# A change to a kernel

A Trainium2 kernel in Tile for eight cores. Each change is traced through the code before it is run; then its result is given, and at the end why.

## The inputs

From the reference program:

~~~python
kernel_name = 'mk_macaron_d1_jaxref_r8_110c62'
~~~

The reference program's inputs, by name, type and shape, before any split over the cores:

~~~text
L0_attn_hidden_states: bfloat16 [1, 2048, 128]
L0_attn_Wq: bfloat16 [128, 128]
L0_attn_Wk: bfloat16 [128, 128]
L0_attn_Wv: bfloat16 [128, 128]
L0_attn_Wg: bfloat16 [128, 128]
L0_attn_Wo: bfloat16 [128, 128]
L0_attn_sk_w1: bfloat16 [128, 16]
L0_attn_sk_w2: bfloat16 [16, 256]
L0_attn_sk_b2: bfloat16 [256]
L0_attn_sv_w1: bfloat16 [128, 16]
L0_attn_sv_w2: bfloat16 [16, 256]
L0_attn_sv_b2: bfloat16 [256]
L0_attn_gnorm_w: bfloat16 [32]
L0_ffn_shared_gate: bfloat16 [256, 128]
L0_ffn_shared_up: bfloat16 [256, 128]
L0_ffn_shared_down: bfloat16 [128, 256]
L0_ffn_gate_w: bfloat16 [8, 128, 256]
L0_ffn_up_w: bfloat16 [8, 128, 256]
L0_ffn_down_w: bfloat16 [8, 256, 128]
L0_ffn_router_w: bfloat16 [8, 128]
L0_ffn_routing_bias: bfloat16 [8]
~~~

## The kernel

This version passes the check below. Parts that the changes do not touch are left out, as marked.

~~~python
import ml_dtypes
import numpy as np
import concourse.bass as bass
from concourse import mybir
F32 = mybir.dt.float32
F32R = mybir.dt.float32r
BF16 = mybir.dt.bfloat16
F16 = mybir.dt.float16
ALU = mybir.AluOpType
ACT = mybir.ActivationFunctionType
AX = mybir.AxisListType
NCORES = 8
T = 256
D = 128
NE = 9
SH = 8
GROUPS = [list(range(8))]
KCOS, KSIN, QCOS, QSIN, B4, B2, ONES, TAB_N = 0, 64, 128, 384, 640, 644, 646, 774
BLK, B4T, CTAB_N = 0, 128, 256
def input_shard_spec():
    return {"L0_attn_hidden_states": (None, ("core_a", "core_b", "hbm"), None)}
def _table():
    half = 16
    inv = (1.0 / 10000.0 ** (np.arange(half, dtype=np.float32) / half)).astype(np.float32)
    tab = np.zeros((NCORES, 128, TAB_N), np.float32)
    p = np.arange(128)
    for r in range(NCORES):
# ... lines 28 to 34 left out
        scale = np.float32(32 ** -0.5)
        tab[r, :, QCOS:QCOS + T] = np.tile(c.T, (4, 1)) * scale
        tab[r, :, QSIN:QSIN + T] = np.tile(s.T, (4, 1)) * scale
# ... lines 38 to 40 left out
    return tab
def _const():
    tab = np.zeros((128, CTAB_N), np.float32)
    p = np.arange(128)
    tab[:, BLK:BLK + 128] = ((p[:, None] // 32) == (p[None, :] // 32)) / 32.0
    tab[:4, B4T:B4T + 128] = np.arange(4)[:, None] == (p[None, :] // 32)
    return tab
def _prefix():
    pre = np.zeros((NCORES, 8, 16, 6, 128), np.float32)
    for r in range(NCORES):
        for p in range(16):
            for g in range(2):
                for h in range(4):
                    pre[r, :r, p, g, 32 * h + 16 * g + p] = 1.0
            for g in range(4):
                for j in range(2):
                    pre[r, :r, p, 2 + g, 64 * j + 16 * g + p] = 1.0
    return pre.reshape(NCORES, 128, 768)
def _select():
    sel = np.zeros((16, 8, 128), np.float32)
    for k in range(16):
        sel[k, k % 8] = 0.5
    return sel.astype(ml_dtypes.bfloat16)
def kernel(tc, ins, outs):
# ... lines 65 to 74 left out
    ):
        def single(shape, dt, name):
            return cp.tile(shape, dt, name=name)
        def bank(name, shape=(128, 512), dt=F32):
            return pm.tile(list(shape), dt, name=name, tag="mm")
        def mm(o, l, r, start=True, stop=True, **kw):
            return nc.tensor.matmul(o, lhsT=l, rhs=r, start=start, stop=stop, skip_group_check=True, **kw)
        E = mybir.EngineType
        by_hand = {E.PE, E.DVE, E.Activation, E.Pool}
# ... lines 84 to 108 left out
        ident = single([128, 128], F32, "ident")
# ... lines 110 to 112 left out
        nc.gpsimd.affine_select(out=ident[:], in_=ident[:], compare_op=ALU.not_equal, fill=1.0,
                                            base=0, pattern=[[-1, 128]], channel_multiplier=1)
        nc.gpsimd.memset(nhalf[:], -0.5)
        busy_w = single([128, 512], BF16, "busy_w")
        nc.vector.memset(busy_w[:], 0.0)
        def busy(n):
            ps = bank("busy")
            for _ in range(n):
                mm(ps[:], busy_w[:, 0:128], busy_w[:])
        busy(8)
        ident_bf = single([128, 128], BF16, "ident_bf")
        ident_h = single([128, 128], F16, "ident_h")
        ones = single([128, 128], F32, "ones")
        nc.vector.memset(ones[:], 1.0)
        ones_bf = single([128, 128], BF16, "ones_bf")
# ... lines 128 to 134 left out
        c32 = single([128, 1], F32, "c32")
        nc.vector.memset(c32[:], 32.0)
        c64 = single([128, 1], F32, "c64")
        nc.vector.memset(c64[:], 64.0)
        xT0 = wp.tile([128, T], F32R, name="xT0", tag="xr")
        x320 = wp.tile([128, T], F32, name="x320", tag="x32")
        mv = single([128, 2, 2], F32, "mv")
        sts = [wp.tile([128, 6], F32, name=f"st{a}", tag="st") for a in range(2)]
# ... lines 143 to 160 left out
        halves = [slice(0, 128), slice(128, 256)]
# ... lines 162 to 165 left out
        for i, src in enumerate((sg_bf, su_bf)):
# ... lines 167 to 183 left out
        ps = bank("psd", (128, 2, 128), BF16)
# ... lines 185 to 192 left out
        startup.__exit__(None, None, None)
        def ffn(*args):
            with tc.manual_schedule(engines=by_hand):
                return ffn_body(*args)
        def ffn_body(xT, x32, res, tag, fill):
# ... lines 198 to 205 left out
            acc = pacc.tile([128, T], F32, name="acc" + tag, tag="acc")
            gs = {}
            def gates(e, act=True):
                g = gs[e] = bank(f"g{tag}{e}")
                for c in range(2):
                    mm(g[:, c * 256:c * 256 + 256], gate[:, e].rearrange("h (p c) -> h c p", c=2)[:, c], xT[:], start=(c == 0))
                if act:
                    silu(e)
            def silu(e):
                sgs[e] = wp.tile([128, 512], F32, name=f"sg{tag}{e}", tag="sg", bufs=NE)
                last["act"] = nc.scalar.activation(sgs[e][:], gs[e][:], ACT.Silu).ins
            def ups(e, split=False):
                u = bank(f"u{tag}{e}")
                for c in range(2):
                    mm(u[:, c * 256:c * 256 + 256], up[:, e].rearrange("h (p c) -> h c p", c=2)[:, c], xws[e][:], start=(c == 0))
                hhs[e] = wp.tile([128, 2, T], F32R, name=f"h{tag}{e}", tag="h", bufs=4)
                if split:
                    for c in range(2):
                        nc.vector.tensor_tensor(hhs[e][:, c], sgs[e][:, c * 256:c * 256 + 256], u[:, c * 256:c * 256 + 256], op=ALU.mult)
                else:
                    nc.vector.tensor_tensor(hhs[e][:].rearrange("p c t -> p (c t)"), sgs[e][:], u[:], op=ALU.mult)
            def downs(e, last_e=False):
                for c in range(2):
                    mm(acc[:], down[:, e, c], hhs[e][:, c], start=False, stop=(last_e and c == 1))
            p = wp.tile([128, 2, 8], F32, name="p" + tag, tag="rp")
            top = wp.tile([128, 2, 8], F32, name="top" + tag, tag="rtop")
            wm = wp.tile([128, 2, 8], F32, name="wm" + tag, tag="rwm")
            sm = wp.tile([128, 2], F32, name="sm" + tag, tag="rsm")
            w = wp.tile([128, 2, 8], F32, name="w" + tag, tag="rw")
            w16 = wp.tile([128, 2, 16], BF16, name="w16" + tag, tag="rw16")
            wT = wp.tile([16, T], BF16, name="wT" + tag, tag="wT")
# ... lines 237 to 263 left out
            def wb(pair):
                b = bank(f"wb{tag}{pair}", (128, 2, 256))
                for j in range(2):
                    mm(b[:, j], sel[:, 2 * pair + j], wT[:], start=(j == 0))
                if pair >= 1:
                    s = wp.tile([128, 2, 256], F32, name=f"wbs{tag}{pair}", tag="wbs", bufs=3)
                    nc.scalar.copy(s[:], b[:])
                    b = s
                wbs[2 * pair] = b[:, 0]
                wbs[2 * pair + 1] = b[:, 1]
            def xw(e):
                t = wp.tile([128, T], F32R, name=f"xw{tag}{e}", tag="xw", bufs=8)
                if e < 2:
                    nc.vector.tensor_tensor(t[:], xT[:].bitcast(F32), wbs[e], op=ALU.mult)
                else:
                    last["pool"] = nc.gpsimd.tensor_tensor(t[:], xT[:].bitcast(F32), wbs[e], op=ALU.mult).ins
                xws[e] = t
# ... lines 281 to 321 left out
        tab = single([128, TAB_N], F32, "tab")
# ... lines 323 to 328 left out
        w12 = single([128, 2, 256], F32R, "w12")
        wa = single([128, 4, D], F32R, "wa")
        wqs = single([128, D], F32R, "wqs")
        wog = single([128, D], F32R, "wog")
# ... lines 333 to 336 left out
        with tc.issue_after(last["pool"]):
# ... lines 338 to 354 left out
            nc.gpsimd.tensor_copy(mone[:], tab[0:8, ONES:ONES + 128])
            neg = single([128, 2, 128], BF16, "neg")
            for i in range(2):
                nc.gpsimd.tensor_scalar(neg[:, i], tri[:], 1.0, 1e30, ALU.subtract, ALU.mult)
            ctab_r = single([128, CTAB_N], F32R, "ctab_r")
            nc.gpsimd.tensor_copy(ctab_r[:], ctab[:])
            Hvf = [single([128, 2, 4, 32], F32R, f"Hvf{a}") for a in range(2)]
# ... lines 362 to 365 left out
        def layernorm(acc, tag, need32, fills):
            ar = single([128, T], F32R, "ar" + tag)
            nc.scalar.copy(ar[:], acc[:])
            fills[0]()
            mm(acc[:], nones_m[:], ar[:], start=False)
            fills[1]()
            sq = wp.tile([128, T], F32R, name="lsq" + tag, tag="lsq")
            nc.scalar.activation(sq[:], acc[:], ACT.Square)
            pvar = bank("pvar" + tag, (128, T))
            mm(pvar[:], ones_m[:], sq[:])
            fills[2]()
            rs = wp.tile([128, T], F32, name="rs" + tag, tag="rs")
            nc.scalar.activation(rs[:], pvar[:], ACT.Ln, bias=eps[:])
            last["act"] = nc.scalar.activation(rs[:], rs[:], ACT.Exp, scale=-0.5).ins
            x32 = None
            if need32:
                x32 = wp.tile([128, T], F32, name="x32" + tag, tag="x32")
                nc.vector.tensor_tensor(x32[:], acc[:], rs[:], op=ALU.mult)
            xr = wp.tile([128, T], F32R, name="xr" + tag, tag="xr")
            nc.vector.tensor_tensor(xr[:], acc[:], rs[:], op=ALU.mult)
            d = single([128, T], F32, "d" + tag)
            nc.vector.tensor_copy(d[:], acc[:])
            return d, xr, x32, ar
        psl = []
        def prep0():
            pw1 = bank("pw1", (16, 2, 128), BF16)
            for i in range(2):
                nc.tensor.transpose(pw1[:, i], w1_bf[:, i], ident_bf[:])
            nc.vector.tensor_copy(w1T[:], pw1[:])
            busy(1)
        def prep1():
            pw12 = bank("pw12", (128, 2, 256))
            for i in range(2):
                mm(pw12[:, i], w1T[:, i], w2_bf[:, i], start=(i == 0))
            nc.vector.tensor_copy(w12[:], pw12[:])
            busy(1)
        def prep2():
            for i in range(2):
                psl.append(bank(f"psl{i}", (128, 2, 256)))
                for a in range(2):
                    mm(psl[i][:, a], ones_bf[0:1, :], b2[:, i], start=(a == 0), stop=False)
            busy(3)
        with tc.manual_schedule(engines={E.PE}):
            y1T, xaT, _, ar1 = layernorm(acc1, "1", False, (prep0, prep1, prep2))
        xa = [xaT[:, halves[a]] for a in range(2)]
        for a in range(2):
            mm(psl[0][:, a], xa[a], w12[:, 0], start=False)
        pkv = bank("pkv", (128, 2, 2, D))
        for a in range(2):
            mm(pkv[:, a].rearrange("p j d -> p (j d)"), xa[a], wa[:, 0:2].rearrange("p j d -> p (j d)"), start=(a == 0))
        for a in range(2):
            mm(psl[1][:, a], xa[a], w12[:, 1], start=False)
        pq = bank("pq", (128, 2, T))
        mm(pq[:, 0], wa[:, 2], xaT[:])
        mm(pq[:, 1], wqs[:], xaT[:], start=False)
        pg = bank("pg", (128, T))
        mm(pg[:], wa[:, 3], xaT[:])
        wkv = [single([128, 2, 256], BF16, f"wkv{i}") for i in range(2)]
        ex = [single([128, 2, 256], F32, f"ex{i}") for i in range(2)]
        kr = single([128, 2, D], F16, "kr")
        v = single([128, 2, D], F16, "v")
        nc.vector.tensor_scalar(ex[0][:], psl[0][:], -32.0, 32.0, ALU.max, ALU.min)
        nc.scalar.activation(wkv[0][:], ex[0][:], ACT.Exp)
        kcos = tab[:, KCOS:KCOS + 64].rearrange("p (a d) -> p a d", a=2).unsqueeze(2)
        ksin = tab[:, KSIN:KSIN + 64].rearrange("p (a d) -> p a d", a=2).unsqueeze(2)
        src = pkv[:, :, 0].rearrange("p a (g d) -> p a g d", d=32)
        t1 = single([128, 2, 4, 32], F32, "t1")
        t2 = single([128, 2, 4, 32], F32, "t2")
        with tc.high_priority():
            nc.vector.tensor_tensor(t1[:], src, kcos.to_broadcast([128, 2, 4, 32]), op=ALU.mult)
            nc.vector.tensor_tensor(t2[:, :, :, 0:16], src[:, :, :, 16:32], ksin[:, :, :, 0:16].to_broadcast([128, 2, 4, 16]), op=ALU.mult)
            nc.vector.tensor_tensor(t2[:, :, :, 16:32], src[:, :, :, 0:16], ksin[:, :, :, 16:32].to_broadcast([128, 2, 4, 16]), op=ALU.mult)
            nc.vector.tensor_tensor(kr[:].rearrange("p a d -> p (a d)"), t1[:].rearrange("p a g d -> p (a g d)"),
                                    t2[:].rearrange("p a g d -> p (a g d)"), op=ALU.add)
        nc.scalar.activation(ex[1][:], psl[1][:], ACT.Relu, bias=c32[:])
        nc.scalar.activation(ex[1][:], ex[1][:], ACT.Relu, bias=c64[:], scale=-1.0)
        nc.scalar.activation(wkv[1][:], ex[1][:], ACT.Exp, bias=c32[:], scale=-1.0)
        nc.scalar.copy(v[:], pkv[:, :, 1])
        def key_states(dst, tiles):
            for h in range(4):
                for a in tiles:
                    mm(dst[32 * h:32 * h + 32, :], kr[:, a, 32 * h:32 * h + 32], wkv[0][:, a, 64 * h:64 * h + 64],
                       start=(a == 0), stop=(a == tiles[-1]), tile_position=(0, 32 * h))
        def value_states(dst, tiles):
            for h in range(4):
                c, j = divmod(h, 2)
                for a in tiles:
                    mm(dst[64 * j:64 * j + 64, 32 * c:32 + 32 * c], wkv[1][:, a, 64 * h:64 * h + 64], v[:, a, 32 * h:32 * h + 32],
                       start=(a == 0), stop=(a == tiles[-1]), tile_position=(0, 64 * j))
        def z_row(i):
            p = bank(f"pzr{i}", (1, 256))
            for a in range(2):
                mm(p[:], ones_bf[:, 0:1], wkv[i][:, a], start=(a == 0), stop=(a == 1))
            nc.scalar.copy(zrow[:, i * 256:i * 256 + 256], p[:])
        stk = single([128, 64], F32R, "stk")
        stv = single([128, 64], F32R, "stv")
        zrow = single([1, 512], F32R, "zrow")
        z_row(0)
        pstk = bank("pstk", (128, 64))
        key_states(pstk, (0, 1))
        nc.vector.tensor_copy(stk[:], pstk[:])
        pkT = bank("pkT", (128, T), F16)
        for a in range(2):
            nc.tensor.transpose(pkT[:, halves[a]], kr[:, a], ident_h[:])
        kT = single([128, T], F16, "kT")
        nc.scalar.copy(kT[:], pkT[:])
        tq = single([128, 2, T], F32, "tq")
        nc.vector.tensor_tensor(tq[:].rearrange("p i t -> p (i t)"), pq[:].rearrange("p i t -> p (i t)"),
                                tab[:, QCOS:QCOS + 2 * T], op=ALU.mult)
        qT = single([128, T], F16, "qT")
        qTr = single([128, T], F32R, "qTr")
        nc.vector.tensor_tensor(qT[:], tq[:, 0], tq[:, 1], op=ALU.add)
        nc.gpsimd.tensor_tensor(qTr[:], tq[:, 0], tq[:, 1], op=ALU.add)
        ST = single([128, 4, 2, 128], F16, "ST")
        for h in range(4):
            hs = slice(32 * h, 32 * h + 32)
            ps = bank(f"S{h}", (128, 2, 128))
            for a in range(2):
                mm(ps[:, a], kT[hs, halves[a]], qT[hs, halves[a]], start=(a == 0))
            nc.vector.tensor_tensor(ST[:, h], ps[:], tri[:].unsqueeze(1).to_broadcast([128, 2, 128]), op=ALU.mult)
        z_row(1)
        pstv = bank("pstv", (128, 64))
        value_states(pstv, (0, 1))
        nc.vector.tensor_copy(stv[:], pstv[:])
        every_k = single([128, 4, 2, 64], F32R, "every_k")
        every_v = single([128, 2, 4, 64], F32R, "every_v")
        zall = single([8, 512], F32R, "zall")
        with tc.collective(replica_groups=GROUPS, shared_outs=[every_k[:], every_v[:], zall[:]], sems=3) as cc:
            rk, rz_, rv = cc.sems
            pat = "R (q p) f -> S (R p) q f"
            nk = cc.remote_dma_broadcast_einops(every_k[:].rearrange("p h g m -> p (h g) m"), stk[:], remote_sem=rk,
                                                repeat=pat, sizes={"p": 16})
            nz = cc.remote_dma_broadcast_einops(zall[:], zrow[:], remote_sem=rz_, repeat="R p f -> S (R p) f")
            nv = cc.remote_dma_broadcast_einops(every_v[:].rearrange("p j g d -> p (j g) d"), stv[:], remote_sem=rv,
                                                repeat=pat, sizes={"p": 16})
            cc.wait_inc(rk, nk, acquire=[every_k[:]])
            cc.wait_inc(rz_, nz, acquire=[zall[:]])
            cc.wait_inc(rv, nv, acquire=[every_v[:]])
        pn = [bank(f"pn{a}", (128, 256)) for a in range(2)]
        for a in range(2):
            for h in range(4):
                mm(pn[a][:, h * 64:h * 64 + 64], ST[:, h, a], wkv[0][:, a, h * 64:h * 64 + 64], start=(h == 0), stop=False)
        pz = [bank(f"pz{i}", (128, 2, 256)) for i in range(2)]
        for i in range(2):
            mm(pz[i][:, 0], tri_bf[:], wkv[i][:, 0], start=True, stop=False)
            mm(pz[i][:, 1], ones_bf[:], wkv[i][:, 0], start=False, stop=False)
            mm(pz[i][:, 1], tri_bf[:], wkv[i][:, 1], start=False, stop=False)
        pst0 = bank("pst0", (128, 128))
        key_states(pst0[:, 0:64], (0,))
        value_states(pst0[:, 64:128], (0,))
        st0 = single([128, 128], F32, "st0")
        nc.scalar.copy(st0[:], pst0[:])
        b4 = tab[:, B4:B4 + 4].unsqueeze(2).to_broadcast([128, 4, 64])
        b2m = tab[:, B2:B2 + 2].unsqueeze(2).to_broadcast([128, 2, 32])
        Hk = [single([128, 4, 64], F32R, f"Hk{a}") for a in range(2)]
        Hk0 = single([128, 4, 64], F32, "Hk0s")
        Hv0 = single([128, 2, 2, 32], F32, "Hv0s")
        nc.gpsimd.tensor_tensor(Hk0[:], st0[:, 0:64].unsqueeze(1).to_broadcast([128, 4, 64]), b4, op=ALU.mult)
        gc = single([128, T], F32, "gc")
        sgt = single([128, T], F32, "sgt")
        nc.vector.tensor_scalar(gc[:], pg[:], -80.0, None, ALU.max)
        nc.scalar.activation(sgt[:], gc[:], ACT.Exp, scale=-1.0)
        nc.scalar.activation(sgt[:], sgt[:], ACT.Ln, bias=1.0)
        nc.scalar.activation(sgt[:], sgt[:], ACT.Exp, scale=-1.0)
        for c in range(2):
            nc.gpsimd.tensor_tensor(Hv0[:, c], st0[:, 64 + 32 * c:96 + 32 * c].unsqueeze(1).to_broadcast([128, 2, 32]), b2m, op=ALU.mult)
        nc.gpsimd.tensor_tensor(sgt[:], sgt[:], gc[:], op=ALU.mult)
        pwv = bank("pwv", (128, 2, T), BF16)
        for c in range(2):
            for a in range(2):
                nc.tensor.transpose(pwv[:, c, halves[a]], wkv[1][:, a, c * 128:c * 128 + 128], ident_bf[:])
        wvT = single([128, 2, T], BF16, "wvT")
        nc.scalar.copy(wvT[:], pwv[:])
        rz = [single([128, 2, 256], F32, f"rz{i}") for i in range(2)]
        with tc.high_priority():
# ... lines 541 to 544 left out
            nc.gpsimd.tensor_tensor(Hk[1][:], Hk[0][:].bitcast(F32), Hk0[:], op=ALU.add)
            for a in range(2):
                mm(pz[0][:, a], mone[:], zall[:, 0:256], start=False)
            nc.scalar.activation(rz[0][:], pz[0][:], ACT.Ln)
            rz_ins = nc.scalar.activation(rz[0][:], rz[0][:], ACT.Exp, scale=-1.0).ins
            for a in range(2):
                mm(pz[1][:, a], mone[:], zall[:, 256:512], start=False)
            with tc.issue_after(rz_ins):
                nc.scalar.activation(rz[1][:], pz[1][:], ACT.Ln)
                nc.scalar.activation(rz[1][:], rz[1][:], ACT.Exp, scale=-1.0)
            for a in range(2):
                mm(pn[a][:], qTr[:, halves[a]], Hk[a][:].rearrange("p h m -> p (h m)"), start=False)
        pv = bank("pv", (128, 2, 2, 32))
        for g in range(4):
            mm(pv[:].rearrange("p j c d -> p (j c d)"), pre_r[:, 2 + g], every_v[:, :, g], start=(g == 0), stop=(g == 3))
        lgt = [single([128, 4, 64], F32, f"lgt{a}") for a in range(2)]
        pp = [single([128, 4, 64], BF16, f"pp{a}") for a in range(2)]
        mx = single([128, 2, 4], F32, "mx")
        sm = single([128, 2, 4], F32, "sm")
        ppT = [single([128, 2, 128], BF16, f"ppT{a}") for a in range(2)]
        ppTr = [single([128, 2, 128], F32R, f"ppTr{a}") for a in range(2)]
        for a in range(2):
            nc.vector.tensor_tensor(lgt[a][:].rearrange("p h m -> p (h m)"), pn[a][:], rz[0][:, a], op=ALU.mult)
            nc.vector.tensor_reduce(mx[:, a], lgt[a][:], axis=AX.X, op=ALU.max)
            nc.vector.tensor_scalar(mx[:, a], mx[:, a], -1.0, None, ALU.mult)
            for h in range(4):
                nc.scalar.activation(lgt[a][:, h], lgt[a][:, h], ACT.Exp, bias=mx[:, a, h:h + 1], accum_out=sm[:, a, h:h + 1])
        for c in range(2):
            nc.vector.tensor_tensor(Hvf[0][:, c, 2 * c:2 * c + 2], pv[:].rearrange("p j c d -> p c j d")[:, c], b2m, op=ALU.mult)
            nc.gpsimd.tensor_tensor(Hvf[1][:, c, 2 * c:2 * c + 2], Hvf[0][:, c, 2 * c:2 * c + 2].bitcast(F32), Hv0[:, c], op=ALU.add)
        for a in range(2):
            nc.vector.tensor_tensor(pp[a][:].rearrange("p h m -> p (h m)"), lgt[a][:].rearrange("p h m -> p (h m)"), rz[1][:, a], op=ALU.mult)
            ppt = bank(f"ppt{a}", (128, 2, 128), BF16)
            for c in range(2):
                nc.tensor.transpose(ppt[:, c], pp[a][:, 2 * c:2 * c + 2].rearrange("p h m -> p (h m)"), ident_bf[:])
            nc.vector.tensor_copy(ppT[a][:], ppt[:])
            nc.gpsimd.tensor_copy(ppTr[a][:], ppT[a][:])
        epsm = single([128, 2, 4], F32, "epsm")
        nc.vector.scalar_tensor_tensor(epsm[:], sm[:], 1e-5, sm[:], ALU.mult, ALU.mult)
        pe = bank("pe", (4, T))
        for a in range(2):
            nc.tensor.transpose(pe[:, halves[a]], epsm[:, a], ident[:])
        epsT = single([4, T], F32R, "epsT")
        nc.scalar.copy(epsT[:], pe[:])
        acc2 = pacc.tile([128, T], F32, name="acc2", tag="acc")
        mm(acc2[:], ident[:], y1T[:], start=True, stop=False)
        for a in range(2):
            ps = [bank(f"A{a}{j}", (128, 2, 128)) for j in range(2)]
            AT = [wp.tile([128, 2, 128], F16, name=f"AT{a}{j}", tag=f"AT{j}") for j in range(2)]
            mm(ps[1][:], ident_bf[:], neg[:], stop=False)
            for c in range(2):
                for j in range(2):
                    ms = slice(64 * j, 64 * j + 64)
                    mm(ps[j][:, c], wvT[ms, c, halves[a]], ppT[a][ms, c], start=(j == 0 and c == 0))
            nc.vector.tensor_tensor(AT[0][:], ps[0][:], tri[:].unsqueeze(1).to_broadcast([128, 2, 128]), op=ALU.mult)
            nc.scalar.activation(AT[1][:], ps[1][:], ACT.Relu)
            po = bank(f"po{a}", (128, 128))
            for c in range(2):
                mm(po[:], Hvf[a][:, c].rearrange("p g d -> p (g d)"), ppTr[a][:, c], start=(c == 0), stop=False)
            for j in range(2):
                for c in range(2):
                    h = 2 * c + j
                    mm(po[32 * h:32 * h + 32, :], v[:, a, 32 * h:32 * h + 32], AT[j][:, c], start=False, tile_position=(0, 32 * h))
            sq = wp.tile([128, 128], F32R, name=f"sq{a}", tag="sq")
            nc.scalar.activation(sq[:], po[:], ACT.Square)
            pss = bank(f"pss{a}", (128, 128))
            mm(pss[:], ctab_r[0:4, B4T:B4T + 128], epsT[:, halves[a]], stop=False)
            mm(pss[:], ctab_r[:, BLK:BLK + 128], sq[:], start=False)
            og = wp.tile([128, 128], F32, name=f"og{a}", tag="og")
            nc.vector.tensor_tensor(og[:], po[:], sgt[:, halves[a]], op=ALU.mult)
            rr = wp.tile([128, 128], F32, name=f"rr{a}", tag="rr")
            nc.scalar.activation(rr[:], pss[:], ACT.Ln)
            nc.scalar.activation(rr[:], rr[:], ACT.Exp, scale=-0.5)
            oT = wp.tile([128, 128], F32R, name=f"oT{a}", tag="oT")
            nc.vector.tensor_tensor(oT[:], og[:], rr[:], op=ALU.mult)
            mm(acc2[:, halves[a]], wog[:], oT[:], start=False, stop=(a == 1))
        with tc.manual_schedule(engines={E.PE}):
# ... lines 622 to 634 left out
        with tc.collective(replica_groups=GROUPS, shared_outs=[alls[:]], sems=1) as cc:
            (recv2,) = cc.sems
            n = cc.remote_dma_broadcast_einops(alls[:], res[:].rearrange("p a d -> p (a d)"), remote_sem=recv2,
                                               repeat="R p f -> S p R f")
            cc.wait_inc(recv2, n, acquire=[alls[:]])
        nc.sync.dma_start(out[0].rearrange("(r a p) d -> p r a d", r=8, p=128),
                          alls[:].rearrange("p r (a d) -> p r a d", a=2))
~~~

## The check

Each version is built for the chip and then run in the instruction-level simulator with its race detector on. The run must end, and the outputs must be finite and agree with the reference within bounds. A version can fail by a data race, a semaphore race, a deadlock, NaN or inf, wrong values, a read of memory that it has not written, or a refusal by the build. The simulator fills memory that was never written with NaN and refuses most reads of bytes that still belong to an earlier tile. Tile gives a tile its slot at its first write; tiles of one tag take their slots in the order in which the code first writes them, while other ready work may be reordered; a deadlock over slots is found when the kernel is built.

## Change 1, to the kernel above

~~~diff
--- before.py
+++ after.py
@@ -15,6 +15,7 @@
 NE = 9
 SH = 8
 GROUPS = [list(range(8))]
+EXP_LO = float(np.exp(-32.0))
 KCOS, KSIN, QCOS, QSIN, B4, B2, ONES, TAB_N = 0, 64, 128, 384, 640, 644, 646, 774
 BLK, B4T, CTAB_N = 0, 128, 256
 def input_shard_spec():
@@ -354,8 +355,9 @@
             mone = single([8, 128], F32R, "mone")
             nc.gpsimd.tensor_copy(mone[:], tab[0:8, ONES:ONES + 128])
             neg = single([128, 2, 128], BF16, "neg")
-            for i in range(2):
-                nc.gpsimd.tensor_scalar(neg[:, i], tri[:], 1.0, 1e30, ALU.subtract, ALU.mult)
+            nc.gpsimd.memset(neg[:], 0.0)
+            nc.gpsimd.affine_select(out=neg[:], in_=neg[:], compare_op=ALU.is_ge, fill=-1e30,
+                                    base=0, pattern=[[0, 2], [1, 128]], channel_multiplier=-1)
             ctab_r = single([128, CTAB_N], F32R, "ctab_r")
             nc.gpsimd.tensor_copy(ctab_r[:], ctab[:])
             Hvf = [single([128, 2, 4, 32], F32R, f"Hvf{a}") for a in range(2)]
@@ -408,39 +410,41 @@
         with tc.manual_schedule(engines={E.PE}):
             y1T, xaT, _, ar1 = layernorm(acc1, "1", False, (prep0, prep1, prep2))
         xa = [xaT[:, halves[a]] for a in range(2)]
-        for a in range(2):
-            mm(psl[0][:, a], xa[a], w12[:, 0], start=False)
-        pkv = bank("pkv", (128, 2, 2, D))
-        for a in range(2):
-            mm(pkv[:, a].rearrange("p j d -> p (j d)"), xa[a], wa[:, 0:2].rearrange("p j d -> p (j d)"), start=(a == 0))
-        for a in range(2):
-            mm(psl[1][:, a], xa[a], w12[:, 1], start=False)
-        pq = bank("pq", (128, 2, T))
-        mm(pq[:, 0], wa[:, 2], xaT[:])
-        mm(pq[:, 1], wqs[:], xaT[:], start=False)
-        pg = bank("pg", (128, T))
-        mm(pg[:], wa[:, 3], xaT[:])
         wkv = [single([128, 2, 256], BF16, f"wkv{i}") for i in range(2)]
         ex = [single([128, 2, 256], F32, f"ex{i}") for i in range(2)]
         kr = single([128, 2, D], F16, "kr")
         v = single([128, 2, D], F16, "v")
-        nc.vector.tensor_scalar(ex[0][:], psl[0][:], -32.0, 32.0, ALU.max, ALU.min)
-        nc.scalar.activation(wkv[0][:], ex[0][:], ACT.Exp)
-        kcos = tab[:, KCOS:KCOS + 64].rearrange("p (a d) -> p a d", a=2).unsqueeze(2)
-        ksin = tab[:, KSIN:KSIN + 64].rearrange("p (a d) -> p a d", a=2).unsqueeze(2)
-        src = pkv[:, :, 0].rearrange("p a (g d) -> p a g d", d=32)
         t1 = single([128, 2, 4, 32], F32, "t1")
         t2 = single([128, 2, 4, 32], F32, "t2")
-        with tc.high_priority():
-            nc.vector.tensor_tensor(t1[:], src, kcos.to_broadcast([128, 2, 4, 32]), op=ALU.mult)
-            nc.vector.tensor_tensor(t2[:, :, :, 0:16], src[:, :, :, 16:32], ksin[:, :, :, 0:16].to_broadcast([128, 2, 4, 16]), op=ALU.mult)
-            nc.vector.tensor_tensor(t2[:, :, :, 16:32], src[:, :, :, 0:16], ksin[:, :, :, 16:32].to_broadcast([128, 2, 4, 16]), op=ALU.mult)
-            nc.vector.tensor_tensor(kr[:].rearrange("p a d -> p (a d)"), t1[:].rearrange("p a g d -> p (a g d)"),
-                                    t2[:].rearrange("p a g d -> p (a g d)"), op=ALU.add)
-        nc.scalar.activation(ex[1][:], psl[1][:], ACT.Relu, bias=c32[:])
-        nc.scalar.activation(ex[1][:], ex[1][:], ACT.Relu, bias=c64[:], scale=-1.0)
-        nc.scalar.activation(wkv[1][:], ex[1][:], ACT.Exp, bias=c32[:], scale=-1.0)
-        nc.scalar.copy(v[:], pkv[:, :, 1])
+        tq = single([128, 2, T], F32, "tq")
+        qT = single([128, T], F16, "qT")
+        qTr = single([128, T], F32R, "qTr")
+        kT = single([128, T], F16, "kT")
+        gc = single([128, T], F32, "gc")
+        sgt = single([128, T], F32, "sgt")
+        stk = single([128, 64], F32R, "stk")
+        stv = single([128, 64], F32R, "stv")
+        zrow = [single([1, 256], F32R, f"zrow{i}") for i in range(2)]
+        st0 = single([128, 128], F32, "st0")
+        ST = single([128, 4, 2, 128], F16, "ST")
+        rz = [single([128, 2, 256], F32, f"rz{i}") for i in range(2)]
+        every_k = single([128, 4, 2, 64], F32R, "every_k")
+        every_v = single([128, 2, 4, 64], F32R, "every_v")
+        zall = [single([8, 256], F32R, f"zall{i}") for i in range(2)]
+        b4 = tab[:, B4:B4 + 4].unsqueeze(2).to_broadcast([128, 4, 64])
+        b2m = tab[:, B2:B2 + 2].unsqueeze(2).to_broadcast([128, 2, 32])
+        Hk = [single([128, 4, 64], F32R, f"Hk{a}") for a in range(2)]
+        Hk0 = single([128, 4, 64], F32, "Hk0s")
+        Hv0 = single([128, 2, 2, 32], F32, "Hv0s")
+        lgt = [single([128, 4, 64], F32, f"lgt{a}") for a in range(2)]
+        pp = [single([128, 4, 64], BF16, f"pp{a}") for a in range(2)]
+        mx = single([128, 2, 4], F32, "mx")
+        sm = single([128, 2, 4], F32, "sm")
+        epsm = single([128, 2, 4], F32, "epsm")
+        epsT = single([4, T], F32R, "epsT")
+        ppT = [single([128, 2, 128], BF16, f"ppT{a}") for a in range(2)]
+        ppTr = [single([128, 2, 128], F32R, f"ppTr{a}") for a in range(2)]
+        wvT = single([128, 2, T], BF16, "wvT")
         def key_states(dst, tiles):
             for h in range(4):
                 for a in tiles:
@@ -456,168 +460,203 @@
             p = bank(f"pzr{i}", (1, 256))
             for a in range(2):
                 mm(p[:], ones_bf[:, 0:1], wkv[i][:, a], start=(a == 0), stop=(a == 1))
-            nc.scalar.copy(zrow[:, i * 256:i * 256 + 256], p[:])
-        stk = single([128, 64], F32R, "stk")
-        stv = single([128, 64], F32R, "stv")
-        zrow = single([1, 512], F32R, "zrow")
-        z_row(0)
-        pstk = bank("pstk", (128, 64))
-        key_states(pstk, (0, 1))
-        nc.vector.tensor_copy(stk[:], pstk[:])
-        pkT = bank("pkT", (128, T), F16)
-        for a in range(2):
-            nc.tensor.transpose(pkT[:, halves[a]], kr[:, a], ident_h[:])
-        kT = single([128, T], F16, "kT")
-        nc.scalar.copy(kT[:], pkT[:])
-        tq = single([128, 2, T], F32, "tq")
-        nc.vector.tensor_tensor(tq[:].rearrange("p i t -> p (i t)"), pq[:].rearrange("p i t -> p (i t)"),
-                                tab[:, QCOS:QCOS + 2 * T], op=ALU.mult)
-        qT = single([128, T], F16, "qT")
-        qTr = single([128, T], F32R, "qTr")
-        nc.vector.tensor_tensor(qT[:], tq[:, 0], tq[:, 1], op=ALU.add)
-        nc.gpsimd.tensor_tensor(qTr[:], tq[:, 0], tq[:, 1], op=ALU.add)
-        ST = single([128, 4, 2, 128], F16, "ST")
-        for h in range(4):
-            hs = slice(32 * h, 32 * h + 32)
-            ps = bank(f"S{h}", (128, 2, 128))
-            for a in range(2):
-                mm(ps[:, a], kT[hs, halves[a]], qT[hs, halves[a]], start=(a == 0))
-            nc.vector.tensor_tensor(ST[:, h], ps[:], tri[:].unsqueeze(1).to_broadcast([128, 2, 128]), op=ALU.mult)
-        z_row(1)
-        pstv = bank("pstv", (128, 64))
-        value_states(pstv, (0, 1))
-        nc.vector.tensor_copy(stv[:], pstv[:])
-        every_k = single([128, 4, 2, 64], F32R, "every_k")
-        every_v = single([128, 2, 4, 64], F32R, "every_v")
-        zall = single([8, 512], F32R, "zall")
-        with tc.collective(replica_groups=GROUPS, shared_outs=[every_k[:], every_v[:], zall[:]], sems=3) as cc:
-            rk, rz_, rv = cc.sems
+            nc.scalar.copy(zrow[i][:], p[:])
+        def z_local(i):
+            p = bank(f"pz{i}", (128, 2, 256))
+            mm(p[:, 0], tri_bf[:], wkv[i][:, 0], start=True, stop=False)
+            mm(p[:, 1], ones_bf[:], wkv[i][:, 0], start=False, stop=False)
+            mm(p[:, 1], tri_bf[:], wkv[i][:, 1], start=False, stop=False)
+            return p
+        def z_inverse(p, i):
+            for a in range(2):
+                mm(p[:, a], mone[:], zall[i][:], start=False)
+            for a in range(2):
+                nc.scalar.activation(rz[i][:, a], p[:, a], ACT.Ln)
+                nc.scalar.activation(rz[i][:, a], rz[i][:, a], ACT.Exp, scale=-1.0)
+        def attention(cc):
+            rk, rz0, rz1, rv = cc.sems
             pat = "R (q p) f -> S (R p) q f"
+            for a in range(2):
+                mm(psl[0][:, a], xa[a], w12[:, 0], start=False)
+            pkv = bank("pkv", (128, 2, 2, D))
+            for a in range(2):
+                mm(pkv[:, a].rearrange("p j d -> p (j d)"), xa[a], wa[:, 0:2].rearrange("p j d -> p (j d)"), start=(a == 0))
+            for a in range(2):
+                mm(psl[1][:, a], xa[a], w12[:, 1], start=False)
+            pq = bank("pq", (128, 2, T))
+            mm(pq[:, 0], wa[:, 2], xaT[:])
+            mm(pq[:, 1], wqs[:], xaT[:], start=False)
+            pg = bank("pg", (128, T))
+            mm(pg[:], wa[:, 3], xaT[:])
+            nc.scalar.activation(ex[0][:], psl[0][:], ACT.Relu, bias=c32[:], scale=-1.0)
+            nc.scalar.activation(wkv[0][:], ex[0][:], ACT.Exp, bias=c32[:], scale=-1.0)
+            kcos = tab[:, KCOS:KCOS + 64].rearrange("p (a d) -> p a d", a=2).unsqueeze(2)
+            ksin = tab[:, KSIN:KSIN + 64].rearrange("p (a d) -> p a d", a=2).unsqueeze(2)
+            src = pkv[:, :, 0].rearrange("p a (g d) -> p a g d", d=32)
+            nc.vector.tensor_tensor(t1[:], src, kcos.to_broadcast([128, 2, 4, 32]), op=ALU.mult)
+            nc.vector.tensor_tensor(t2[:, :, :, 0:16], src[:, :, :, 16:32], ksin[:, :, :, 0:16].to_broadcast([128, 2, 4, 16]), op=ALU.mult)
+            nc.vector.tensor_tensor(t2[:, :, :, 16:32], src[:, :, :, 0:16], ksin[:, :, :, 16:32].to_broadcast([128, 2, 4, 16]), op=ALU.mult)
+            nc.vector.tensor_tensor(kr[:].rearrange("p a d -> p (a d)"), t1[:].rearrange("p a g d -> p (a g d)"),
+                                    t2[:].rearrange("p a g d -> p (a g d)"), op=ALU.add)
+            nc.vector.tensor_scalar(wkv[0][:], wkv[0][:], EXP_LO, None, ALU.max)
+            nc.scalar.activation(ex[1][:], psl[1][:], ACT.Relu, bias=c32[:])
+            nc.scalar.copy(gc[:], pg[:])
+            pstk = bank("pstk", (128, 64))
+            key_states(pstk, (0, 1))
+            nc.vector.tensor_copy(stk[:], pstk[:])
+            z_row(0)
             nk = cc.remote_dma_broadcast_einops(every_k[:].rearrange("p h g m -> p (h g) m"), stk[:], remote_sem=rk,
                                                 repeat=pat, sizes={"p": 16})
-            nz = cc.remote_dma_broadcast_einops(zall[:], zrow[:], remote_sem=rz_, repeat="R p f -> S (R p) f")
-            nv = cc.remote_dma_broadcast_einops(every_v[:].rearrange("p j g d -> p (j g) d"), stv[:], remote_sem=rv,
-                                                repeat=pat, sizes={"p": 16})
-            cc.wait_inc(rk, nk, acquire=[every_k[:]])
-            cc.wait_inc(rz_, nz, acquire=[zall[:]])
-            cc.wait_inc(rv, nv, acquire=[every_v[:]])
-        pn = [bank(f"pn{a}", (128, 256)) for a in range(2)]
-        for a in range(2):
-            for h in range(4):
-                mm(pn[a][:, h * 64:h * 64 + 64], ST[:, h, a], wkv[0][:, a, h * 64:h * 64 + 64], start=(h == 0), stop=False)
-        pz = [bank(f"pz{i}", (128, 2, 256)) for i in range(2)]
-        for i in range(2):
-            mm(pz[i][:, 0], tri_bf[:], wkv[i][:, 0], start=True, stop=False)
-            mm(pz[i][:, 1], ones_bf[:], wkv[i][:, 0], start=False, stop=False)
-            mm(pz[i][:, 1], tri_bf[:], wkv[i][:, 1], start=False, stop=False)
-        pst0 = bank("pst0", (128, 128))
-        key_states(pst0[:, 0:64], (0,))
-        value_states(pst0[:, 64:128], (0,))
-        st0 = single([128, 128], F32, "st0")
-        nc.scalar.copy(st0[:], pst0[:])
-        b4 = tab[:, B4:B4 + 4].unsqueeze(2).to_broadcast([128, 4, 64])
-        b2m = tab[:, B2:B2 + 2].unsqueeze(2).to_broadcast([128, 2, 32])
-        Hk = [single([128, 4, 64], F32R, f"Hk{a}") for a in range(2)]
-        Hk0 = single([128, 4, 64], F32, "Hk0s")
-        Hv0 = single([128, 2, 2, 32], F32, "Hv0s")
-        nc.gpsimd.tensor_tensor(Hk0[:], st0[:, 0:64].unsqueeze(1).to_broadcast([128, 4, 64]), b4, op=ALU.mult)
-        gc = single([128, T], F32, "gc")
-        sgt = single([128, T], F32, "sgt")
-        nc.vector.tensor_scalar(gc[:], pg[:], -80.0, None, ALU.max)
-        nc.scalar.activation(sgt[:], gc[:], ACT.Exp, scale=-1.0)
-        nc.scalar.activation(sgt[:], sgt[:], ACT.Ln, bias=1.0)
-        nc.scalar.activation(sgt[:], sgt[:], ACT.Exp, scale=-1.0)
-        for c in range(2):
-            nc.gpsimd.tensor_tensor(Hv0[:, c], st0[:, 64 + 32 * c:96 + 32 * c].unsqueeze(1).to_broadcast([128, 2, 32]), b2m, op=ALU.mult)
-        nc.gpsimd.tensor_tensor(sgt[:], sgt[:], gc[:], op=ALU.mult)
-        pwv = bank("pwv", (128, 2, T), BF16)
-        for c in range(2):
-            for a in range(2):
-                nc.tensor.transpose(pwv[:, c, halves[a]], wkv[1][:, a, c * 128:c * 128 + 128], ident_bf[:])
-        wvT = single([128, 2, T], BF16, "wvT")
-        nc.scalar.copy(wvT[:], pwv[:])
-        rz = [single([128, 2, 256], F32, f"rz{i}") for i in range(2)]
-        with tc.high_priority():
+            n0 = cc.remote_dma_broadcast_einops(zall[0][:], zrow[0][:], remote_sem=rz0, repeat="R p f -> S (R p) f")
+            pkT = bank("pkT", (128, T), F16)
+            for a in range(2):
+                nc.tensor.transpose(pkT[:, halves[a]], kr[:, a], ident_h[:])
+            nc.scalar.copy(kT[:], pkT[:])
+            nc.vector.tensor_tensor(tq[:].rearrange("p i t -> p (i t)"), pq[:].rearrange("p i t -> p (i t)"),
+                                    tab[:, QCOS:QCOS + 2 * T], op=ALU.mult)
+            nc.vector.tensor_tensor(qT[:], tq[:, 0], tq[:, 1], op=ALU.add)
+            nc.gpsimd.tensor_tensor(qTr[:], tq[:, 0], tq[:, 1], op=ALU.add)
+            pz0 = z_local(0)
+            nc.scalar.activation(ex[1][:], ex[1][:], ACT.Relu, bias=c64[:], scale=-1.0)
+            nc.scalar.activation(wkv[1][:], ex[1][:], ACT.Exp, bias=c32[:], scale=-1.0)
+            nc.scalar.copy(v[:], pkv[:, :, 1])
+            for g in range(2):
+                ps = bank(f"S{g}", (128, 2, 2, 128))
+                for i in range(2):
+                    hs = slice(64 * g + 32 * i, 64 * g + 32 * i + 32)
+                    for a in range(2):
+                        mm(ps[:, i, a], kT[hs, halves[a]], qT[hs, halves[a]], start=(i == 0 and a == 0))
+                nc.vector.tensor_tensor(ST[:, 2 * g:2 * g + 2].rearrange("p h a t -> p (h a) t"), ps[:].rearrange("p h a t -> p (h a) t"),
+                                        tri[:].unsqueeze(1).to_broadcast([128, 4, 128]), op=ALU.mult)
+            z_inverse(pz0, 0)
+            z_row(1)
+            n1 = cc.remote_dma_broadcast_einops(zall[1][:], zrow[1][:], remote_sem=rz1, repeat="R p f -> S (R p) f")
             pk = bank("pk", (128, 4, 64))
             for g in range(2):
                 mm(pk[:], pre_r[:, g], every_k[:, :, g], start=(g == 0), stop=(g == 1))
             nc.vector.tensor_tensor(Hk[0][:], pk[:], b4, op=ALU.mult)
+            pstv = bank("pstv", (128, 64))
+            value_states(pstv, (0, 1))
+            nc.vector.tensor_copy(stv[:], pstv[:])
+            nv = cc.remote_dma_broadcast_einops(every_v[:].rearrange("p j g d -> p (j g) d"), stv[:], remote_sem=rv,
+                                                repeat=pat, sizes={"p": 16})
+            pst0 = bank("pst0", (128, 128))
+            key_states(pst0[:, 0:64], (0,))
+            value_states(pst0[:, 64:128], (0,))
+            nc.scalar.copy(st0[:], pst0[:])
+            nc.gpsimd.tensor_tensor(Hk0[:], st0[:, 0:64].unsqueeze(1).to_broadcast([128, 4, 64]), b4, op=ALU.mult)
             nc.gpsimd.tensor_tensor(Hk[1][:], Hk[0][:].bitcast(F32), Hk0[:], op=ALU.add)
-            for a in range(2):
-                mm(pz[0][:, a], mone[:], zall[:, 0:256], start=False)
-            nc.scalar.activation(rz[0][:], pz[0][:], ACT.Ln)
-            rz_ins = nc.scalar.activation(rz[0][:], rz[0][:], ACT.Exp, scale=-1.0).ins
-            for a in range(2):
-                mm(pz[1][:, a], mone[:], zall[:, 256:512], start=False)
-            with tc.issue_after(rz_ins):
-                nc.scalar.activation(rz[1][:], pz[1][:], ACT.Ln)
-                nc.scalar.activation(rz[1][:], rz[1][:], ACT.Exp, scale=-1.0)
-            for a in range(2):
+            cc.wait_inc(rk, nk, acquire=[every_k[:]])
+            cc.wait_inc(rz0, n0, acquire=[zall[0][:]])
+            cc.wait_inc(rz1, n1, acquire=[zall[1][:]])
+            cc.wait_inc(rv, nv, acquire=[every_v[:]])
+            pn = [bank(f"pn{a}", (128, 256)) for a in range(2)]
+            for a in range(2):
+                for h in range(4):
+                    mm(pn[a][:, h * 64:h * 64 + 64], ST[:, h, a], wkv[0][:, a, h * 64:h * 64 + 64], start=(h == 0), stop=False)
                 mm(pn[a][:], qTr[:, halves[a]], Hk[a][:].rearrange("p h m -> p (h m)"), start=False)
-        pv = bank("pv", (128, 2, 2, 32))
-        for g in range(4):
-            mm(pv[:].rearrange("p j c d -> p (j c d)"), pre_r[:, 2 + g], every_v[:, :, g], start=(g == 0), stop=(g == 3))
-        lgt = [single([128, 4, 64], F32, f"lgt{a}") for a in range(2)]
-        pp = [single([128, 4, 64], BF16, f"pp{a}") for a in range(2)]
-        mx = single([128, 2, 4], F32, "mx")
-        sm = single([128, 2, 4], F32, "sm")
-        ppT = [single([128, 2, 128], BF16, f"ppT{a}") for a in range(2)]
-        ppTr = [single([128, 2, 128], F32R, f"ppTr{a}") for a in range(2)]
-        for a in range(2):
-            nc.vector.tensor_tensor(lgt[a][:].rearrange("p h m -> p (h m)"), pn[a][:], rz[0][:, a], op=ALU.mult)
-            nc.vector.tensor_reduce(mx[:, a], lgt[a][:], axis=AX.X, op=ALU.max)
-            nc.vector.tensor_scalar(mx[:, a], mx[:, a], -1.0, None, ALU.mult)
-            for h in range(4):
-                nc.scalar.activation(lgt[a][:, h], lgt[a][:, h], ACT.Exp, bias=mx[:, a, h:h + 1], accum_out=sm[:, a, h:h + 1])
-        for c in range(2):
-            nc.vector.tensor_tensor(Hvf[0][:, c, 2 * c:2 * c + 2], pv[:].rearrange("p j c d -> p c j d")[:, c], b2m, op=ALU.mult)
-            nc.gpsimd.tensor_tensor(Hvf[1][:, c, 2 * c:2 * c + 2], Hvf[0][:, c, 2 * c:2 * c + 2].bitcast(F32), Hv0[:, c], op=ALU.add)
-        for a in range(2):
-            nc.vector.tensor_tensor(pp[a][:].rearrange("p h m -> p (h m)"), lgt[a][:].rearrange("p h m -> p (h m)"), rz[1][:, a], op=ALU.mult)
-            ppt = bank(f"ppt{a}", (128, 2, 128), BF16)
+            pz1 = z_local(1)
+            z_inverse(pz1, 1)
+            pwv = bank("pwv", (128, 2, T), BF16)
             for c in range(2):
-                nc.tensor.transpose(ppt[:, c], pp[a][:, 2 * c:2 * c + 2].rearrange("p h m -> p (h m)"), ident_bf[:])
-            nc.vector.tensor_copy(ppT[a][:], ppt[:])
-            nc.gpsimd.tensor_copy(ppTr[a][:], ppT[a][:])
-        epsm = single([128, 2, 4], F32, "epsm")
-        nc.vector.scalar_tensor_tensor(epsm[:], sm[:], 1e-5, sm[:], ALU.mult, ALU.mult)
-        pe = bank("pe", (4, T))
-        for a in range(2):
-            nc.tensor.transpose(pe[:, halves[a]], epsm[:, a], ident[:])
-        epsT = single([4, T], F32R, "epsT")
-        nc.scalar.copy(epsT[:], pe[:])
-        acc2 = pacc.tile([128, T], F32, name="acc2", tag="acc")
-        mm(acc2[:], ident[:], y1T[:], start=True, stop=False)
-        for a in range(2):
-            ps = [bank(f"A{a}{j}", (128, 2, 128)) for j in range(2)]
-            AT = [wp.tile([128, 2, 128], F16, name=f"AT{a}{j}", tag=f"AT{j}") for j in range(2)]
-            mm(ps[1][:], ident_bf[:], neg[:], stop=False)
+                for a in range(2):
+                    nc.tensor.transpose(pwv[:, c, halves[a]], wkv[1][:, a, c * 128:c * 128 + 128], ident_bf[:])
             for c in range(2):
+                nc.gpsimd.tensor_tensor(Hv0[:, c], st0[:, 64 + 32 * c:96 + 32 * c].unsqueeze(1).to_broadcast([128, 2, 32]), b2m, op=ALU.mult)
+            pv = bank("pv", (128, 2, 2, 32))
+            for g in range(4):
+                mm(pv[:].rearrange("p j c d -> p (j c d)"), pre_r[:, 2 + g], every_v[:, :, g], start=(g == 0), stop=(g == 3))
+            for a in range(2):
+                nc.vector.tensor_tensor(lgt[a][:].rearrange("p h m -> p (h m)"), pn[a][:], rz[0][:, a], op=ALU.mult)
+                nc.vector.tensor_reduce(mx[:, a], lgt[a][:], axis=AX.X, op=ALU.max)
+                nc.vector.tensor_scalar(mx[:, a], mx[:, a], -1.0, None, ALU.mult)
+                for h in range(4):
+                    nc.scalar.activation(lgt[a][:, h], lgt[a][:, h], ACT.Exp, bias=mx[:, a, h:h + 1])
+                if a == 0:
+                    nc.scalar.copy(wvT[:], pwv[:])
+            for c in range(2):
+                nc.vector.tensor_tensor(Hvf[0][:, c, 2 * c:2 * c + 2], pv[:].rearrange("p j c d -> p c j d")[:, c], b2m, op=ALU.mult)
+                nc.gpsimd.tensor_tensor(Hvf[1][:, c, 2 * c:2 * c + 2], Hvf[0][:, c, 2 * c:2 * c + 2].bitcast(F32), Hv0[:, c], op=ALU.add)
+            nc.gpsimd.tensor_scalar(sgt[:], gc[:], -80.0, None, ALU.max)
+            nc.scalar.activation(sgt[:], sgt[:], ACT.Exp, scale=-1.0)
+            nc.scalar.activation(sgt[:], sgt[:], ACT.Ln, bias=1.0)
+            nc.scalar.activation(sgt[:], sgt[:], ACT.Exp, scale=-1.0)
+            ppt = []
+            for a in range(2):
+                nc.vector.tensor_tensor(pp[a][:].rearrange("p h m -> p (h m)"), lgt[a][:].rearrange("p h m -> p (h m)"), rz[1][:, a], op=ALU.mult)
+                ppt.append(bank(f"ppt{a}", (128, 2, 128), BF16))
+                for c in range(2):
+                    nc.tensor.transpose(ppt[a][:, c], pp[a][:, 2 * c:2 * c + 2].rearrange("p h m -> p (h m)"), ident_bf[:])
+                if a == 0:
+                    nc.vector.tensor_reduce(sm[:, 0], lgt[0][:], axis=AX.X, op=ALU.add)
+            acc2 = pacc.tile([128, T], F32, name="acc2", tag="acc")
+            mm(acc2[:], ident[:], y1T[:], start=True, stop=False)
+            ps, AT, po = {}, {}, {}
+            for a in range(2):
+                nc.vector.tensor_copy(ppT[a][:], ppt[a][:])
+                nc.gpsimd.tensor_copy(ppTr[a][:], ppT[a][:])
+                if a == 0:
+                    nc.vector.tensor_reduce(sm[:, 1], lgt[1][:], axis=AX.X, op=ALU.add)
+            nc.gpsimd.tensor_tensor(sgt[:], sgt[:], gc[:], op=ALU.mult)
+            nc.vector.scalar_tensor_tensor(epsm[:], sm[:], 1e-5, sm[:], ALU.mult, ALU.mult)
+            def weights(a):
                 for j in range(2):
-                    ms = slice(64 * j, 64 * j + 64)
-                    mm(ps[j][:, c], wvT[ms, c, halves[a]], ppT[a][ms, c], start=(j == 0 and c == 0))
-            nc.vector.tensor_tensor(AT[0][:], ps[0][:], tri[:].unsqueeze(1).to_broadcast([128, 2, 128]), op=ALU.mult)
-            nc.scalar.activation(AT[1][:], ps[1][:], ACT.Relu)
-            po = bank(f"po{a}", (128, 128))
-            for c in range(2):
-                mm(po[:], Hvf[a][:, c].rearrange("p g d -> p (g d)"), ppTr[a][:, c], start=(c == 0), stop=False)
-            for j in range(2):
+                    ps[a, j] = bank(f"A{a}{j}", (128, 2, 128))
+                    AT[a, j] = wp.tile([128, 2, 128], F16, name=f"AT{a}{j}", tag=f"AT{j}")
+                mm(ps[a, 1][:], ident_bf[:], neg[:], stop=False)
+                for j in (1, 0):
+                    for c in range(2):
+                        ms = slice(64 * j, 64 * j + 64)
+                        mm(ps[a, j][:, c], wvT[ms, c, halves[a]], ppT[a][ms, c], start=(j == 0 and c == 0))
+                nc.scalar.activation(AT[a, 1][:], ps[a, 1][:], ACT.Relu)
+                nc.vector.tensor_tensor(AT[a, 0][:], ps[a, 0][:], tri[:].unsqueeze(1).to_broadcast([128, 2, 128]), op=ALU.mult)
+            def value_pass(a):
+                po[a] = bank(f"po{a}", (128, 128))
                 for c in range(2):
-                    h = 2 * c + j
-                    mm(po[32 * h:32 * h + 32, :], v[:, a, 32 * h:32 * h + 32], AT[j][:, c], start=False, tile_position=(0, 32 * h))
-            sq = wp.tile([128, 128], F32R, name=f"sq{a}", tag="sq")
-            nc.scalar.activation(sq[:], po[:], ACT.Square)
-            pss = bank(f"pss{a}", (128, 128))
-            mm(pss[:], ctab_r[0:4, B4T:B4T + 128], epsT[:, halves[a]], stop=False)
-            mm(pss[:], ctab_r[:, BLK:BLK + 128], sq[:], start=False)
-            og = wp.tile([128, 128], F32, name=f"og{a}", tag="og")
-            nc.vector.tensor_tensor(og[:], po[:], sgt[:, halves[a]], op=ALU.mult)
-            rr = wp.tile([128, 128], F32, name=f"rr{a}", tag="rr")
-            nc.scalar.activation(rr[:], pss[:], ACT.Ln)
-            nc.scalar.activation(rr[:], rr[:], ACT.Exp, scale=-0.5)
-            oT = wp.tile([128, 128], F32R, name=f"oT{a}", tag="oT")
-            nc.vector.tensor_tensor(oT[:], og[:], rr[:], op=ALU.mult)
-            mm(acc2[:, halves[a]], wog[:], oT[:], start=False, stop=(a == 1))
+                    mm(po[a][:], Hvf[a][:, c].rearrange("p g d -> p (g d)"), ppTr[a][:, c], start=(c == 0), stop=False)
+                for j in (1, 0):
+                    for c in range(2):
+                        h = 2 * c + j
+                        mm(po[a][32 * h:32 * h + 32, :], v[:, a, 32 * h:32 * h + 32], AT[a, j][:, c], start=False, tile_position=(0, 32 * h))
+            weights(0)
+            pe = bank("pe", (4, T))
+            for a in range(2):
+                nc.tensor.transpose(pe[:, halves[a]], epsm[:, a], ident[:])
+            nc.scalar.copy(epsT[:], pe[:])
+            weights(1)
+            value_pass(0)
+            pss, og, sq, rr, oT = {}, {}, {}, {}, {}
+            def square(a):
+                sq[a] = wp.tile([128, 128], F32R, name=f"sq{a}", tag="sq")
+                nc.scalar.activation(sq[a][:], po[a][:], ACT.Square)
+            def gated(a):
+                og[a] = wp.tile([128, 128], F32, name=f"og{a}", tag="og")
+                nc.vector.tensor_tensor(og[a][:], po[a][:], sgt[:, halves[a]], op=ALU.mult)
+            def mean_square(a):
+                pss[a] = bank(f"pss{a}", (128, 128))
+                mm(pss[a][:], ctab_r[0:4, B4T:B4T + 128], epsT[:, halves[a]], stop=False)
+                mm(pss[a][:], ctab_r[:, BLK:BLK + 128], sq[a][:], start=False)
+            def norm(a):
+                rr[a] = wp.tile([128, 128], F32, name=f"rr{a}", tag="rr")
+                nc.scalar.activation(rr[a][:], pss[a][:], ACT.Ln)
+                nc.scalar.activation(rr[a][:], rr[a][:], ACT.Exp, scale=-0.5)
+                oT[a] = wp.tile([128, 128], F32R, name=f"oT{a}", tag="oT")
+                nc.vector.tensor_tensor(oT[a][:], og[a][:], rr[a][:], op=ALU.mult)
+            square(0)
+            gated(0)
+            value_pass(1)
+            mean_square(0)
+            square(1)
+            gated(1)
+            norm(0)
+            mean_square(1)
+            norm(1)
+            for a in range(2):
+                mm(acc2[:, halves[a]], wog[:], oT[a][:], start=False, stop=(a == 1))
+            return acc2
+        with tc.manual_schedule(engines=by_hand):
+            with tc.collective(replica_groups=GROUPS, shared_outs=[every_k[:], every_v[:], zall[0][:], zall[1][:]], sems=4) as cc:
+                acc2 = attention(cc)
         with tc.manual_schedule(engines={E.PE}):
             x2T, xT2, x322, ar2 = layernorm(acc2, "2", True, (lambda: busy(2), lambda: busy(2), lambda: busy(3)))
         with tc.issue_after(last["act"]):
~~~

### Trace

1. Hunks in order.
 - `EXP_LO` is a host constant.
 - `neg` is now built by a memset and `affine_select` on Pool.
 - The projection block moves into `attention(cc)`. Its SBUF tiles are declared up front, and `zrow`/`zall` split into two tiles of 256.
 - `z_local` and `z_inverse` replace the `pz` loop.
 - `attention` runs under `manual_schedule(engines=by_hand)` inside one collective with `sems=4`. It contains the sends, S (two banks `S0`, `S1` instead of four), the states, the four `wait_inc`, the softmax and the output.
 - `ex[0]` now uses Relu/Exp plus a max. `accum_out` becomes `tensor_reduce`. `gc` becomes a copy, with the max on Pool.
 - Tags `sq`, `og`, `rr`, `oT`, `AT0`, `AT1` are reused across two halves.

2. `neg`: the predicate value is `base + channel_multiplier*p + 0*i + 1*t = t - p`. At p=5, t=3 it is -2, so is_ge fails and -1e30 is filled. At t=5 it is 0, so 0 is kept. The old form was (tri-1)*1e30, which is 0 where tri is 1. tri is 1 for t >= p if it is the causal mask over [key, query], as its use on `ps[:, a]` (keys on partitions) implies. The values agree, and Pool writes SBUF only.

3. Clamp: Relu(32 - x), then Exp(32 - that), gives exp(min(x, 32)). `tensor_scalar(wkv[0], EXP_LO, max)` then raises the floor to exp(-32). For x=-100: Relu gives 132, Exp(-100) is about 0, and the max restores exp(-32). For x=40: Relu gives 0, so exp(32). This matches the old clamp. The max precedes `key_states` and `z_row(0)` in the code, so both read the clamped value.

4. Gate: `gc` is now unclamped. `sgt = max(gc, -80)` on Pool reads SBUF, and Exp/Ln/Exp give the sigmoid. The final multiply uses raw `gc`; for gc=-90 the product is about -90*exp(-80), negligible. `pg` is read by ACT, not Pool. `sm` by `tensor_reduce` of the exponentials: `sm[:,0]` after pp[0] and `sm[:,1]` later, both before `epsm`. It is written before it is read.

5. PSUM slots under the hand order. Live at `pstk`: psl0, psl1, pkv, pq, pg, pstk, six at most. psl0, psl1 and pg are freed by ACT lines that stand before pstk. At `pz0`, pkv is still held until `nc.scalar.copy(v[:]...)`, and that copy needs nothing from a later bank. In the middle: pn0, pn1, pz1, pwv, pv make five, all read before the A banks are written. Last: po0, po1, pss0, pss1. The pool's bank count is in the omitted lines, but no line shown makes an earlier bank's reader wait for a later bank. The two-trip tags: `AT0` and `AT1` are written for a=0 and a=1 before `value_pass(0)` is issued. With one slot each, `weights(1)` would wait for a reader behind it; wp's default count is in the left-out lines, so no finding rests on it.

6. `S`. Old: `ps = bank(f"S{h}", ...)` with `hs = 32h..32h+32`, so each bank gets matmuls from one row group. New, g=0: `ps = bank("S0", (128, 2, 2, 128))`, 512 fp32, exactly one bank.
 - i=0: hs = 0:32, columns 0–255, start at a=0.
 - i=1: hs = 32:64, columns 256–511, start False.
 - g=1: hs = 64:96 and 96:128 into S1.

 The flags are sound: the start clears the whole bank's bits, and later columns find them clear and overwrite. Is the concurrency also sound? K is 32 and the operands start at partition 0 then 32, so the row tiles are 0 and 32. Both write all 128 partitions of one bank. The Trainium skill's PSUM page says that different row tiles cannot access one PSUM bank at the same time, that software must keep them apart, and that the collision was measured as error or wrong sums. Its TensorE page says that matmuls in distinct row groups run concurrently, about 4 ns apart. Between `(i=0,a=1)` and `(i=1,a=0)` the code has only PE queue order: same engine, no semaphore. Tile serialises pairs of two engines, not two TensorE row tiles. Nothing shown closes this one. By contrast, the A banks keep one `j` (row tile 64j) per bank except for the full-height identity matmul, whose rows overlap.

7. The collective waits. Sends stand in the code as nk, n0, n1, nv. The waits are all together after `Hk[1]`: `cc.wait_inc(rk, nk, acquire=[every_k[:]])`, then rz0, rz1, rv. Which reads precede them?
 - `z_inverse(pz0, 0)` runs `mm(p[:, a], mone[:], zall[0][:], start=False)` for a=0, 1. It stands before `z_row(1)`, well before `wait_inc(rz0, ...)`.
 - `mm(pk[:], pre_r[:, g], every_k[:, :, g], ...)` for g=0, 1 stands before `wait_inc(rk, ...)`.

 Could a dependency on the send order them? A dependency on this core's own send can at best cover its own write. `repeat="R p f -> S (R p) f"` fills eight rows of zall[0] from eight cores, and seven come from peers. The only thing tied to peers' arrival is the semaphore rz0 reaching n0, and that is acquired later. The reads stand in the code before the wait. In the old code all four reads stood after the `with` block.

8. Remaining reads: `zall[1]` in `z_inverse(pz1, 1)` and `every_v` in `pv` stand after the waits, so those are ordered. Four semaphores are unpacked for `sems=4`, each with one send and one wait: the counts fit. The first two transfers are the exposed ones.

9. Weighing. Two places stand open. The S banks take concurrent writes from two row tiles. The reads of `zall[0]` and `every_k` have no order against the peers' remote writes to the same SBUF bytes. Both are accesses that nothing orders, and the S one comes first in PE order. The early read could instead show as a read of unwritten memory, if the peers are late, but the race holds on every schedule. The forecast is a data race.

Verdict before the run: it fails with a data race (chance of passing: 6 in 100).

### Result

The version failed with a data race.

~~~text
concourse.bass_interp.WorkerRaceCondition: Worker process crashed during simulation: 1 (exit code 1), 2 (exit code 1), 3 (exit code 1), 4 (exit code 1), 5 (exit code 1), 6 (exit code 1), 7 (exit code 1), 8 (exit code 1)
Worker 1 raised bass_rust.PsumBankConflict: PSUM bank conflict (core 0): PE WRITE(S0_604) and the earlier PE WRITE(S0_604) both use PSUM bank 6, partitions 0-31, and nothing orders them: the earlier instruction is PE instruction #198 and engine PE is only synchronized with PE instructions through #188. PSUM collision: two Tensor Engine matmuls from different row tiles (stationary operands at SBUF partitions 0 and 32, tiling mode 32x128) write the same PSUM bank quadrant (partitions 0-127 and 0-127) without ordering. The PE array runs different row tiles of one tiling mode concurrently; on trn2 [cut]
Prior Instruction I-606 :  PE Matmult out=[dt.float32@S0_604_set+128:[[512, 128], [1, 128]]] in=[dt.float16@qT_514_set+128:[[256, 32], [1, 128]], dt.float16@kT_516_set+128:[[256, 32], [1, 128]]] start_tensor_calc=False stop_tensor_calc=True tile_size=(32, 128) tile_position=(0, 0) ldweights=False  layer=timed_kernel
Current Instruction I-607 :  PE Matmult out=[dt.float32@S0_604_set+256:[[512, 128], [1, 128]]] in=[dt.float16@qT_514_set+8192:[[256, 32], [1, 128]], dt.float16@kT_516_set+8192:[[256, 32], [1, 128]]] start_tensor_calc=False stop_tensor_calc=True tile_size=(32, 128) tile_position=(32, 0) ldweights=False  layer=timed_kernel
Prior Instruction Traceback:
File "kernel.py", line 659, in kernel
acc2 = attention(cc)
File "kernel.py", line 528, in attention
mm(ps[:, i, a], kT[hs, halves[a]], qT[hs, halves[a]], start=(i == 0 and a == 0))
File "kernel.py", line 82, in mm
return nc.tensor.matmul(o, lhsT=l, rhs=r, start=start, stop=stop, skip_group_check=True, 
~~~

## Trying a fix

Step 6 found it: I-606 is (i=0, a=1) at tile_position (0, 0), I-607 is (i=1, a=0) at (32, 0); both write S0_604 in bank 6. Each head needs its own bank. Step 7's early reads of zall[0] and every_k need their wait_inc first.

~~~diff
--- before.py
+++ after.py
@@ -521,15 +521,15 @@
             nc.scalar.activation(wkv[1][:], ex[1][:], ACT.Exp, bias=c32[:], scale=-1.0)
             nc.scalar.copy(v[:], pkv[:, :, 1])
-            for g in range(2):
-                ps = bank(f"S{g}", (128, 2, 2, 128))
-                for i in range(2):
-                    hs = slice(64 * g + 32 * i, 64 * g + 32 * i + 32)
-                    for a in range(2):
-                        mm(ps[:, i, a], kT[hs, halves[a]], qT[hs, halves[a]], start=(i == 0 and a == 0))
-                nc.vector.tensor_tensor(ST[:, 2 * g:2 * g + 2].rearrange("p h a t -> p (h a) t"), ps[:].rearrange("p h a t -> p (h a) t"),
-                                        tri[:].unsqueeze(1).to_broadcast([128, 4, 128]), op=ALU.mult)
+            for h in range(4):
+                hs = slice(32 * h, 32 * h + 32)
+                ps = bank(f"S{h}", (128, 2, 128))
+                for a in range(2):
+                    mm(ps[:, a], kT[hs, halves[a]], qT[hs, halves[a]], start=(a == 0))
+                nc.vector.tensor_tensor(ST[:, h], ps[:], tri[:].unsqueeze(1).to_broadcast([128, 2, 128]), op=ALU.mult)
+            cc.wait_inc(rz0, n0, acquire=[zall[0][:]])
             z_inverse(pz0, 0)
             z_row(1)
             n1 = cc.remote_dma_broadcast_einops(zall[1][:], zrow[1][:], remote_sem=rz1, repeat="R p f -> S (R p) f")
+            cc.wait_inc(rk, nk, acquire=[every_k[:]])
             pk = bank("pk", (128, 4, 64))
             for g in range(2):
@@ -547,6 +547,4 @@
             nc.gpsimd.tensor_tensor(Hk0[:], st0[:, 0:64].unsqueeze(1).to_broadcast([128, 4, 64]), b4, op=ALU.mult)
             nc.gpsimd.tensor_tensor(Hk[1][:], Hk[0][:].bitcast(F32), Hk0[:], op=ALU.add)
-            cc.wait_inc(rk, nk, acquire=[every_k[:]])
-            cc.wait_inc(rz0, n0, acquire=[zall[0][:]])
             cc.wait_inc(rz1, n1, acquire=[zall[1][:]])
             cc.wait_inc(rv, nv, acquire=[every_v[:]])
~~~

Every S bank again takes one row tile, and both early readers stand after the wait_inc that acquires their buffer. These `wait_inc` calls hold no engine, and the sends they count precede them on every core, so no cycle arises. Two more S banks rotate while pz0 is held; their readers on DVE follow directly, so slots likely suffice. The large reordering may still hide another fault behind the first collision. Chance of passing: 77 in 100.

The patched version passed the check.

The run confirms a passing build and simulation, so the four S banks found slots; the forecast's "slots likely suffice" was a guess at the left-out bank count. No chip ran it. The patch cures both faults, though the moved waits were not tested alone. "Each head needs its own bank" was too strict: two heads may share a bank if their row tiles are ordered by more than the PE queue. The patch gives up holding two heads in one S bank, so DVE does four score multiplies, not two. Hand-ordered PE work from each of the two moved reads on now waits for peers.

## Why change 1 failed

The deciding rule is on the Trainium skill's PSUM page: different row tiles may not write one bank at the same time, and software must order them. Disjoint columns do not help, and queue order on PE is not enough. Before the change, `bank(f"S{h}", (128, 2, 128))` gave each bank one row group, which protected these lines. A chip would be harmed: the PSUM page reports error 1004 at 4 or more fp32 columns per matmul, and each here has 128.

The early reads have their own rule: `wait_inc` orders the accesses to its acquired buffer that follow it in the code, not those that stand before it.

The trace in hindsight. The forecast was right, by the right cause. Step 6 decided it.

Step 5 is false in "that copy needs nothing from a later bank" and "no line shown makes an earlier bank's reader wait for a later bank". Under the hand order, `nc.scalar.copy(kT[:], pkT[:])` stands before the copy of `v` on ACT, so the reader of `pkv` waits for `pkT`; likewise the DVE reader of `pq` stands behind the copy from `pstk`. The step left the bank and slot counts open, since their lines are left out; step 2 inferred the orientation of `tri` from its use, since its definition is left out too.

Step 7's second fault, reads of `zall[0]` and `every_k` before their `wait_inc`, is real by that call's rule, but the failing run stopped earlier, at the S matmuls, and never showed it.

To carry over. When a change packs several small-K matmuls into one PSUM bank, list the stationary operand's partitions (start and K) for each write: row tiles of one tiling mode that share no rows and write the same bank and quadrants need more than PE queue order, even in disjoint columns.
